# A change to a kernel

A Trainium2 kernel in raw Bass. Each change is traced through the code before it is run; then its result is given, and at the end why.

## The inputs

From the reference program:

~~~python
kernel_name = 'mk_gnn_ffn_d1_gnn_r8_6e23d5'
~~~

The reference program's inputs, by name, type and shape:

~~~text
x: float32 [6250, 256]
src: int32 [100000]
dst: int32 [100000]
edge_attr_256: float32 [100000, 256]
L0_gnn_W1: float32 [512, 256]
L0_gnn_b1: float32 [256]
L0_gnn_W2: float32 [256, 256]
L0_gnn_b2: float32 [256]
L0_gnn_W3: float32 [256, 256]
L0_gnn_b3: float32 [256]
L0_ffn_W_fx: float32 [256, 512]
L0_ffn_b_fx: float32 [512]
L0_ffn_W_x: float32 [256, 512]
L0_ffn_b_x: float32 [512]
L0_ffn_W_slice: float32 [64, 64]
L0_ffn_b_slice: float32 [64]
L0_ffn_W_q: float32 [64, 64]
L0_ffn_W_k: float32 [64, 64]
L0_ffn_W_v: float32 [64, 64]
L0_ffn_W_out: float32 [512, 256]
L0_ffn_b_out: float32 [256]
L0_ffn_temperature: float32 [1, 8, 1, 1]
~~~

## The kernel

This version passes the check below. Parts that the changes do not touch are left out, as marked.

~~~python
from contextlib import ExitStack
import concourse.bass as bass
from concourse import mybir
F32 = mybir.dt.float32
BF16 = mybir.dt.bfloat16
I32 = mybir.dt.int32
U16 = mybir.dt.uint16
ALU = mybir.AluOpType
ACT = mybir.ActivationFunctionType
AX = mybir.AxisListType
P = 128
UNROLL = 4
# ... lines 13 to 26 left out
def past(t, n):
    return not isinstance(t, int) or t >= n
def before(t, n):
    return not isinstance(t, int) or t < n
def sums_ahead(c, groups):
    if isinstance(c, int):
        return 2 * min(c, PAIRED) + CHUNK_GROUPS * max(0, c - PAIRED)
    return c * 2 if groups == 2 else c * CHUNK_GROUPS - 2 * PAIRED
def run_chunks(eng, step, peel_front, last_trip, total, apart=False):
# ... lines 36 to 38 left out
    for lo, hi, groups in loops if apart else [(peel_front, PAIRED // UNROLL, 2)]:
        with eng.Fori(lo, hi) as i:
# ... lines 41 to 44 left out
    with eng.Fori(PAIRED // UNROLL + 1, last_trip) as i:
# ... lines 46 to 49 left out
def run_steps(eng, step, total, peel_front, loop_trips):
    first = peel_front * UNROLL
    for t in range(first):
        step(t, t % UNROLL, t // UNROLL)
    with eng.Fori(peel_front, peel_front + loop_trips) as i:
        for s in range(UNROLL):
            step(i * UNROLL + s, s, i)
    for t in range((peel_front + loop_trips) * UNROLL, total):
        step(t, t % UNROLL, t // UNROLL)
def build(nc, x, dst, edges, w1, b1, w2, b2, w3, b3, w_fx, b_fx, w_x, b_x, w_slice, b_slice,
          w_q, w_k, w_v, w_out, b_out, temperature, out):
    N, F = x.shape
    E = edges.shape[0]
    KF = F // P
    H = temperature.shape[1]
    D, G = w_slice.shape
    S = H * G
    PAIRS = S // P
    TILES = -(-N // P)
# ... lines 69 to 74 left out
    CHUNK_EDGES = CHUNK_GROUPS * GROUP
    FULL_CHUNKS = E // CHUNK_EDGES
    TAIL_GROUPS = GROUPS - FULL_CHUNKS * CHUNK_GROUPS
    EDGE_TRIPS = FULL_CHUNKS // UNROLL
    PAIRED_TRIPS = PAIRED // UNROLL
    FEW = CHUNKS - PAIRED
    ALL_SUMS = 2 * PAIRED + CHUNK_GROUPS * (FULL_CHUNKS - PAIRED) + TAIL_GROUPS
    WIDE = 488
    WIDES = -(-(N + WINDOW) // WIDE)
    AGG = WIDE * WIDES
    CLEAR_A = KF * AGG * 5 // 8
    SCALE = float(D) ** -0.5
# ... lines 87 to 92 stand in the diff
        def sem(name):
            return ctx.enter_context(nc.semaphore(name))
        x_sb = sb("x_sb", [P, TILES, F])
        big = sb("big", [P, KF * AGG + KF * NPAD])
        agg = big[:, 0:KF * AGG].rearrange("p (h n) -> p h n", h=KF)
        h1x = big[:, KF * AGG:].rearrange("p (h n) -> p h n", h=KF)
# ... lines 99 to 102 left out
        ring_mem = sb("ring_mem", [P, UNROLL * CHUNK_GROUPS * ROWS_PER_PART * F])
# ... lines 104 to 107 left out
        h1_t = part(0, 1024).rearrange("p (m n) -> p m n", m=KF)
        h2_t = part(1024, 1024).rearrange("p (m n) -> p m n", m=KF)
        wfx_sb = part(2048, 1024).rearrange("p (k n) -> p k n", k=KF)
        wout_sb = part(3072, 1024).rearrange("p (j n) -> p j n", j=PAIRS)
        bout_bc = part(4096, 256)
        wqkv = part(4352, 384).rearrange("p (w n) -> p w n", w=3)
# ... lines 114 to 119 stand in the diff
        den = part(1024, 256)
        raw = part(1280, 256)
        tok = part(1536, 256)
        k_t = part(1792, 256)
        ones = part(7936, P // 2)
        att_mx = part(8000, 4)
# ... lines 126 to 131 left out
        stage = soft
# ... lines 133 to 136 left out
        wc = side[:, 0:1024].rearrange("p (k n) -> p k n", k=KF)
        c_bc = side[:, 1024:1536]
        w1b_sb = side[:, 1536:2048].rearrange("p (k n) -> p k n", k=KF)
        m_blk = side[:, 2048:3072].rearrange("p (j n) -> p j n", j=PAIRS)
        halves = side[:, 2048:3072].bitcast(U16).rearrange("p (b h n) -> p b h n", b=2, h=2)
# ... lines 142 to 144 left out
        xn = sb("xn", [P, UNROLL, F])
        xo = xn
        vw = xn[:, :, :]
        ln_t = sb("ln_t", [P, KF, 2 * P])
        w1a_sb = sb("w1a_sb", [P, KF, F])
# ... lines 150 to 158 left out
        ident = sb("ident", [P, P])
        iota_w = sb("iota_w", [P, WINDOW])
        rel = sb("rel", [P, CHUNKS, SUBTILES])
        base_i = xn[:, 2:4, :].rearrange("p b f -> p (b f)").bitcast(I32)
# ... lines 163 to 172 left out
        row_ok = sb("row_ok", [P, 1])
# ... lines 174 to 184 left out
        mx = sb("mx", [P, UNROLL, H])
        sm = sb("sm", [P, UNROLL, H])
        rc = sb("rc", [P, UNROLL, H])
# ... lines 188 to 193 left out
        ps = ctx.enter_context(nc.psum_tensor("ps", [P, 8, 512], F32))
# ... lines 195 to 226 left out
        h1x_ready = sem("h1x_ready")
        wx_ready = sem("wx_ready")
# ... lines 229 to 238 left out
        l2_psum = sem("l2_psum")
        h2_ready = sem("h2_ready")
        l3_psum = sem("l3_psum")
        x2_ready = sem("x2_ready")
# ... lines 243 to 246 left out
        rstd2_ready = sem("rstd2_ready")
        fold_v = sem("fold_v")
# ... lines 249 to 252 left out
        logits_ready = sem("logits_ready")
        biased = sem("biased")
        max_ready = sem("max_ready")
        shifted = sem("shifted")
        exp_ready = sem("exp_ready")
        total_ready = sem("total_ready")
        recip_ready = sem("recip_ready")
        sw_ready = sem("sw_ready")
        xn_used = sem("xn_used")
        split_ready = sem("split_ready")
        turned = [sem(f"turned{b}") for b in range(2)]
        sw_summed = sem("sw_summed")
# ... lines 265 to 268 left out
        att_clear = sem("att_clear")
# ... lines 270 to 277 left out
        def words(v):
            return v.bitcast(U16).rearrange("p (n h) -> p h n", h=2)
# ... lines 280 to 282 left out
        def _(sp):
            def chunk_rows(c, groups):
                rows = edges[bass.ds(c * CHUNK_EDGES, CHUNK_EDGES), :]
# ... lines 286 to 303 left out
            def chunk(c, s, i, groups):
# ... lines 305 to 332 left out
            sp.dma_start(w1b_sb, w1[F:2 * F, :].rearrange("(k p) n -> p k n", p=P)).then_inc(w1b_in, 16)
            for k in range(KF):
                sp.dma_start(wx[k], w_x[k * P:(k + 1) * P, :]).then_inc(fold_in, 16)
            sp.dma_start(b3_bc, b3.rearrange("(a n) -> a n", a=1).broadcast_to([P, F])).then_inc(b3_in, 16)
            sp.dma_start(bx_col, b_x.rearrange("(j p) -> p j", p=P), allow_slow_non_contiguous=True).then_inc(fold_in, 16)
            sp.dma_start(bsl_bc, b_slice.rearrange("(a g) -> a g", a=1).broadcast_to([P, G])).then_inc(fold_in, 16)
# ... lines 339 to 341 left out
            for hh in range(2):
                sp.dma_start(blk_s[hh * D:(hh + 1) * D, hh * G:(hh + 1) * G], w_slice).then_inc(fold_in, 16)
# ... lines 344 to 381 left out
            sp.dma_start(bout_bc, b_out.rearrange("(a n) -> a n", a=1).broadcast_to([P, F])).then_inc(late_in, 16)
# ... lines 383 to 387 left out
            def turn_tile(t, s, i):
                sp.wait_ge(split_ready, t + 1)
                sp.dma_start_transpose(sw_t[:, bass.ds(t, 1), :, :].rearrange("p t h (j n) -> p (t h j) n", n=P),
                                       halves[:, s % 2].rearrange("p h n -> p (h n)")).then_inc(turned[s % 2], 16)
            run_steps(sp, turn_tile, TILES, 1, MLP_CHUNKS - 1)
            def store(t, s, i):
# ... lines 394 to 397 left out
                elif isinstance(t, int) and t == TILES - 1:
                    sp.wait_ge(y_ready, TILES)
                    sp.dma_start(out[t * P:N, :], o_sb[0:LAST_ROWS, s, :]).then_inc(y_out[0], 16)
            run_steps(sp, store, TILES, 0, MLP_CHUNKS)
            sp.wait_ge(y_out[0], 16 * (MLP_CHUNKS + 1))
            sp.wait_ge(y_out[1], 16 * MLP_CHUNKS)
        @block.gpsimd
        def _(pool):
            pool.memset(zero[:, :], 0.0).then_inc(agg_clear, 1)
            pool.memset(dst_few[0:FEW, TAIL_GROUPS * GROUP:CHUNK_EDGES], 0).then_inc(dst_clear, 1)
            pool.memset(ident[:, :], 0.0).then_inc(consts, 1)
            pool.wait_ge(consts, 1)
            pool.affine_select(out=ident[:, :], in_=ident[:, :], compare_op=ALU.not_equal, fill=1.0, base=0,
# ... lines 411 to 422 left out
            def rstd(mv, dest, n, ready, tiles_ready, step_sem, done, count):
                pool.wait_ge(ready, tiles_ready)
                pool.tensor_tensor(var_e[:, 0:n], mv, eps[:, 0:n], ALU.add).then_inc(step_sem, 1)
                pool.wait_ge(step_sem, count)
                pool.tensor_tensor(dest, var_e[:, 0:n], half[:, 0:n], ALU.pow).then_inc(done, 1)
            def ln_pair(i, n):
                pool.wait_ge(mv1_ready, i * 2 + n)
                if past(i, 1):
                    pool.wait_ge(xn1_ready, i * 2)
                pool.tensor_tensor(var_e[:, 0:n], mv1[:, 0:n, 1], eps[:, 0:n], ALU.add)
                pool.tensor_tensor(shift1[:, 0:n], mv1[:, 0:n, 0], minus[:, 0:n], ALU.mult).then_inc(var1_ready, 1)
# ... lines 434 to 436 left out
                pool.tensor_tensor(shift1[:, 0:n], shift1[:, 0:n], rstd1[:, 0:n], ALU.mult).then_inc(rstd1_ready, 1)
            ln_pair(0, 2)
            with pool.Fori(1, EDGE_TRIPS) as i:
                ln_pair(i, 2)
            ln_pair(EDGE_TRIPS, 1)
# ... lines 442 to 445 left out
            def add_b3(i, n):
                pool.tensor_tensor(tiles_of(i * 4, n), tiles_of(i * 4, n),
                                   b3_bc.unsqueeze(1).broadcast_to([P, n, F]), ALU.add).then_inc(xb3_ready, 1)
            def rstd_chunk(i, n):
                rstd(mv4[:, 0:n, 1], rstd2[:, bass.ds(i * 4, n)], n, mv2_ready, i * 4 + n, var2_ready,
                     rstd2_ready, i + 1)
            add_b3(0, 4)
            add_b3(1, 4)
# ... lines 454 to 484 stand in the diff
            for blk in (q_blk, v_blk, a_blk):
                pool.memset(blk, 0.0).then_inc(att_clear, 1)
            pool.wait_ge(late_in, 16 * 10)
            pool.wait_ge(att_t, 11)
            def residual(t, s, i):
                if past(t, UNROLL):
                    pool.wait_ge(y_ready, t - UNROLL + 1)
                pool.tensor_tensor(xo[:, s, :], x_sb[:, bass.ds(t, 1), :].rearrange("p a f -> p (a f)"),
                                   bout_bc, ALU.add).then_inc(xo_ready, 1)
            run_steps(pool, residual, TILES, 1, MLP_CHUNKS - 1)
        @block.scalar
        def _(act):
            act.dma_start(w1a_sb[:, :, :], w1[0:F, :].rearrange("(k p) n -> p k n", p=P)).then_inc(mlp_in, 16)
# ... lines 498 to 500 left out
            act.activation(big[:, 0:CLEAR_A], zero[:, 0:1].broadcast_to([P, CLEAR_A]), ACT.Copy).then_inc(agg_clear, 1)
            act.wait_ge(mlp_in, 16 * 3)
            def norm_rows(i, n):
                act.wait_ge(rstd1_ready, i + 1)
                for a in range(n):
                    act.activation(xn[:, a, :], x_sb[:, bass.ds(i * 2 + a, 1), :].rearrange("p a f -> p (a f)"),
                                   ACT.Identity, bias=shift1[:, a:a + 1], scale=rstd1[:, a:a + 1]).then_inc(xn1_ready, 1)
            def copy_ln_t(i, n, bank):
                act.wait_ge(ln_tp, i + 1)
                act.activation(ln_t[:, :, 0:n * P], ps[:, bank, :].rearrange("p (k c) -> p k c", k=KF)[:, :, 0:n * P],
                               ACT.Copy).then_inc(ln_t_ready, 1)
            def copy_h1x(i, n, m, bank):
                act.wait_ge(h1x_psum, i * 2 + (m + 1))
                act.activation(h1x[:, m, bass.ds(i * 2 * P, n * P)], ps[:, bank, m * 256:m * 256 + n * P],
                               ACT.Identity, bias=b1_sb[:, m:m + 1]).then_inc(h1x_ready, 1)
            def evacuate(c, s, i, groups):
                cols = groups // 2 * F
                act.wait_ge(win_psum, c + 1)
                act.activation(win_sb[:, s % 2, 0:cols], ps[:, SUM_BANKS[s % 2], 0:cols], ACT.Copy).then_inc(win_ready, 1)
                if past(c, UNROLL):
# ... lines 521 to 527 left out
            run_chunks(act, evacuate, 1, EDGE_TRIPS, CHUNKS)
            norm_rows(EDGE_TRIPS, 1)
            copy_h1x(EDGE_TRIPS - 1, 2, 0, 5)
            copy_h1x(EDGE_TRIPS - 1, 2, 1, 4)
            act.wait_ge(fold_t, 1)
            for k in range(KF):
                act.activation(wx_t[:, k].rearrange("p j n -> p (j n)"), ps[:, k, :], ACT.Copy).then_inc(wx_ready, 1)
# ... lines 535 to 568 stand in the diff
            act.wait_ge(xn_used, TILES)
            act.activation(s_t[:, 1, :], ps[:, 5, :], ACT.Copy).then_inc(att_a, 1)
            act.wait_ge(biased, TILES)
            for b in range(2):
                act.wait_ge(turned[b], 16 * 2)
            merge_early(0)
            merge_early(1)
            act.wait_ge(att_clear, 4)
            act.wait_ge(att_p, 1)
            act.activation(q_blk[0:D, :, 0:G], ps[0:D, 0, 0:PAIRS * G].rearrange("p (j g) -> p j g", j=PAIRS),
                           ACT.Copy, scale=SCALE).then_inc(att_a, 1)
            act.wait_ge(att_p, 3)
            for hh in range(2):
                act.activation(v_blk[hh * D:(hh + 1) * D, :, hh * G:(hh + 1) * G],
                               ps[hh * D:(hh + 1) * D, 7, 0:PAIRS * G].rearrange("p (j g) -> p j g", j=PAIRS),
                               ACT.Copy).then_inc(att_a, 1)
            act.wait_ge(att_v, 11)
            act.activation(att, att, ACT.Exp).then_inc(att_a, 1)
            for b in range(2):
                act.wait_ge(att_t, 5 + b)
                act.activation(vw[:, 2 * b:2 * b + 2, :], ps[:, 4 + b, :].rearrange("p (j f) -> p j f", f=F),
                               ACT.Copy).then_inc(att_a, 1)
# ... lines 591 to 593 left out
            for j in (1, 3):
                act.wait_ge(att_t, 8 + j)
                act.activation(m_blk[:, j, :], ps[:, M_BANKS[j], 0:F], ACT.Copy, scale=att_rc[:, j:j + 1]).then_inc(att_a, 1)
            merge_early(2)
            merge_early(3)
            def stage_step(t, s, i):
                if not past(t, UNROLL):
                    return
                if past(t, 2 * UNROLL):
                    act.wait_ge(y_psum, t - UNROLL + 1)
                act.activation(words(stage[:, s, :]), sw_t[:, bass.ds(t, 1)].rearrange("p t h n -> p (t h) n"),
                               ACT.Copy).then_inc(staged, 1)
            act.wait_ge(att_t, 11)
            run_steps(act, stage_step, TILES, 2, MLP_CHUNKS - 2)
        @block.vector
        def _(dve):
# ... lines 610 to 614 left out
            def one_hot(c, b):
                where = rel[:, bass.ds(c, 1), :].rearrange("p c t -> p (c t)")
                shape = [P, SUBTILES, WINDOW]
                dve.tensor_tensor(hot[:, b], iota_w[:, :].unsqueeze(1).broadcast_to(shape),
                                  where.unsqueeze(2).broadcast_to(shape), ALU.is_equal).then_inc(hot_ready, 1)
            def relative(rows, base, ids, to):
                n = base.shape[1]
                of = ids[0:rows, :].rearrange("c (g e) -> c g e", g=n)
                dve.wait_ge(prep_v, then(dve.tensor_reduce(base, of, AX.X, ALU.min)))
                dve.wait_ge(prep_v, then(dve.tensor_scalar(base, base, 0.0, float(N), ALU.max, ALU.min)))
                for g in range(n):
                    made = then(dve.tensor_scalar(to[0:rows, :].rearrange("c (g e) -> c g e", g=n)[:, g, :], of[:, g, :],
                                                  base[:, g:g + 1], None, ALU.subtract))
                return made
            def into_table(c0, n, bank):
# ... lines 630 to 638 left out
            dve.tensor_scalar(row_ok[:, :], row_no[:, :], float(LAST_ROWS), None, ALU.is_lt).then_inc(groups_added, CREDIT)
# ... lines 640 to 658 left out
            def far_flag():
                dve.wait_ge(prep_t, 3)
                dve.wait_ge(prep_v, then(dve.tensor_reduce(far_col[0:1, 0:1], ps[0:1, 5, 0:P], AX.X, ALU.max)))
# ... lines 662 to 674 left out
            def chunk(c, s, i, groups):
# ... lines 676 to 680 left out
                if s == 0:
                    n_regs = min(UNROLL, CHUNKS - c) * groups if isinstance(c, int) else UNROLL * groups
# ... lines 683 to 685 left out
                for g in range(groups if before(c, FULL_CHUNKS) else TAIL_GROUPS):
                    dve.wait_ge(groups_added, sums_ahead(c, groups) + (CREDIT + g))
                    win = agg[:, :, bass.ds(base_of[s * groups + g], WINDOW)]
                    pair = ps[:, TURN_BANKS[s], (g // 2) * F:(g // 2 + 1) * F].rearrange("p (h n) -> p h n", h=KF)
                    dve.tensor_tensor(win, win, pair[:, :, (g % 2) * WINDOW:(g % 2 + 1) * WINDOW],
                                      ALU.add).then_inc(groups_added, 1)
                if isinstance(c, int) and c == UNROLL + 1:
                    far_flag()
                if before(c, FULL_CHUNKS - 1):
# ... lines 695 to 700 left out
                if isinstance(c, int) and c == FULL_CHUNKS - 2:
                    dve.wait_ge(x_tail_in, 16)
                    norm_stats(EDGE_TRIPS, 0)
                    dve.wait_ge(rstd1_ready, EDGE_TRIPS)
                    norm_sums(EDGE_TRIPS, 1)
            run_chunks(dve, chunk, 2, EDGE_TRIPS - 1, CHUNKS)
            with dve.If(far_reg[0] > 0):
                dve.wait_ge(groups_added, CREDIT + ALL_SUMS)
                dve.wait_ge(fold_t, 1)
                for n in range(512 // WINDOW):
                    dve.tensor_scalar(g_iota[:, n * WINDOW:(n + 1) * WINDOW], iota_w[:, :], float(n * WINDOW), None,
                                      ALU.add).then_inc(gen_v, 1)
# ... lines 713 to 715 left out
                def far_chunk(c, steps):
# ... lines 717 to 719 left out
                    dve.tensor_scalar(g_cov, rel[:, bass.ds(c, 1), :].rearrange("p c t -> p (c t)"),
                                      float(WINDOW), float(4 * AGG), ALU.is_lt, ALU.mult).then_inc(gen_v, 1)
                    dve.wait_ge(gen_v, ahead + 2)
                    dve.tensor_tensor(g_abs, g_abs, g_cov, ALU.add).then_inc(gen_v, 1)
                    for half_of, tiles in enumerate(steps):
                        for w in range(WIDES):
# ... lines 726 to 734 left out
                            last = dve.tensor_tensor(view, view, ps[:, 0:2, 0:WIDE], ALU.add)
                            last.then_inc(groups_added, 1)
                            dve.wait_ge(groups_added, c * (2 * WIDES) + (CREDIT + ALL_SUMS + turn + 1))
                    dve.memset(g_cov, 0.0).then_inc(gen_group, 1)
                with dve.Fori(0, FULL_CHUNKS) as c:
                    far_chunk(c, [range(0, UNROLL), range(UNROLL, SUBTILES)])
                far_chunk(FULL_CHUNKS, [range(0, UNROLL), range(UNROLL, UNROLL + ROWS_PER_PART)])
            def add_h1(i, cols, bank=0):
# ... lines 743 to 756 stand in the diff
                    dve.bn_stats(bn6[:, a, :], x_sb[:, bass.ds(i * 4 + a, 1), :].rearrange("p a f -> p (a f)")
                                 ).then_inc(bn2_done, 1)
                dve.wait_ge(bn2_done, i * 4 + n)
                dve.tensor_copy(carrier[:, :], bn6[:, 0, 0:1])
                for a in range(n):
                    dve.bn_aggr(mv4[:, a, :], bn6[:, a, :]).then_inc(mv2_ready, 1)
                dve.wait_ge(mv2_ready, i * 4 + n)
                dve.tensor_copy(mean2[:, bass.ds(i * 4, n)], mv4[:, 0:n, 0]).then_inc(mean2_ready, 1)
            def heads(v):
                return v.rearrange("p (h g) -> p h g", h=H)
            folded = [0]
            def fold_step(ins):
                ins.then_inc(fold_v, 1)
# ... lines 770 to 772 left out
            dve.wait_ge(fold_v, fold_step(dve.tensor_scalar(inv_temp, temp_bc, 0.1, 5.0, ALU.max, ALU.min)))
            fold_step(dve.reciprocal(inv_temp, inv_temp))
            fold_step(dve.tensor_copy(bx_rep, bx_col.unsqueeze(2).broadcast_to([P, PAIRS, P])))
            inv_all = inv_temp.unsqueeze(2).broadcast_to([P, H, G])
            dve.wait_ge(h1x_ready, 2 * EDGE_TRIPS)
            add_h1(0, 4 * P, bank=2)
            dve.wait_ge(l2_psum, 1)
            add_h1(1, 4 * P)
            dve.wait_ge(fold_t, 2)
            for k in range(KF):
                fold_step(dve.tensor_tensor(heads(wc[:, k, :]), heads(ps[:, 6 + k, :]), inv_all, ALU.mult))
            residual(0, 4)
            add_h1(2, 4 * P)
            dve.wait_ge(fold_t, 3)
            dve.wait_ge(fold_v, fold_step(dve.tensor_tensor(heads(c_bc), heads(ps[:, 6, :]),
# ... lines 788 to 839 stand in the diff
                n_att[0] += 1
                return n_att[0]
            def by_pair(v):
                return v.rearrange("p (j g) -> p j g", j=PAIRS)
            dve.wait_ge(s_half, 1)
# ... lines 845 to 847 left out
            att_step(dve.tensor_scalar(den, ps[:, 0, 0:PAIRS * G], EPS_NORM, None, ALU.add))
            n_raw = att_step(dve.tensor_tensor(by_pair(raw), by_pair(ps[:, 0, 0:PAIRS * G]),
                                               bfx_col.unsqueeze(2).broadcast_to([P, PAIRS, G]), ALU.mult))
            dve.wait_ge(att_v, n_raw)
            att_step(dve.reciprocal(den, den))
            for k in range(KF):
                dve.wait_ge(att_t, 2 + k)
                n = att_step(dve.tensor_tensor(raw, ps[:, 1 + k, 0:PAIRS * G], raw, ALU.add))
                dve.wait_ge(att_v, n)
            att_step(dve.tensor_tensor(tok, raw, den, ALU.mult))
            dve.wait_ge(att_clear, 4)
            dve.wait_ge(att_p, 1)
            att_step(dve.tensor_scalar(q_blk[D:P, :, G:P], by_pair(ps[D:P, 0, 0:PAIRS * G]), SCALE, None, ALU.mult))
            dve.wait_ge(att_p, 2)
            att_step(dve.tensor_copy(k_t, ps[:, 3, 0:PAIRS * G]))
            dve.wait_ge(att_t, 4)
            scores = by_pair(ps[:, 2, 0:PAIRS * G])
            n = att_step(dve.tensor_reduce(att_mx, scores, AX.X, ALU.max))
            dve.wait_ge(att_v, n)
            att_step(dve.tensor_tensor(by_pair(att), scores, att_mx.unsqueeze(2).broadcast_to([P, PAIRS, G]),
                                       ALU.subtract))
            dve.wait_ge(att_a, 5)
            n_sum = att_step(dve.tensor_reduce(att_sm, by_pair(att), AX.X, ALU.add))
            dve.wait_ge(att_t, 7)
            turned_att = ps[0:G, 6, :].rearrange("p (j n) -> p j n", j=PAIRS)
            for hh in (1, 0):
                att_step(dve.tensor_copy(a_blk[hh * G:(hh + 1) * G, :, hh * G:(hh + 1) * G],
                                         turned_att[:, :, hh * G:(hh + 1) * G]))
            dve.wait_ge(att_v, n_sum)
            n = att_step(dve.reciprocal(att_rc, att_sm))
# ... lines 878 to 880 left out
            for j in (0, 2):
                dve.wait_ge(att_t, 8 + j)
                att_step(dve.tensor_scalar(m_blk[:, j, :], ps[:, M_BANKS[j], 0:F], att_rc[:, j:j + 1], None, ALU.mult))
            def finish(t, s, i):
                dve.wait_ge(y_psum, t + 1)
                dve.wait_ge(xo_ready, t + 1)
                if past(t, UNROLL):
                    dve.wait_ge(y_out[s // 2], i * 16)
                dve.tensor_tensor(o_sb[:, s, :], ps[:, s, 0:F], xo[:, s, :], ALU.add).then_inc(y_ready, 1)
            run_steps(dve, finish, TILES, 1, MLP_CHUNKS - 1)
        @block.tensor
        def _(pe):
            mm = nc.tensor.matmul
            tr = nc.tensor.transpose
            pe.wait_ge(consts, 6)
            def keep_busy(times, blocks, bank):
                for _ in range(times):
                    mm(ps[:, bank, 0:blocks * P].rearrange("p (a n) -> p a n", n=P), lhsT=ident[:, :],
                       rhs=ident[:, :].unsqueeze(1).broadcast_to([P, blocks, P]), start=True, stop=True)
            def into_columns(rows, groups, of, bank):
                by_tile = of[0:rows, :].rearrange("c (g p k) -> c g k p", g=groups, p=P)
# ... lines 902 to 915 left out
            def far_row():
                tr(ps[0:1, 5, 0:P], far_one[:, 0:1], ident[:, :]).then_inc(prep_t, 1)
# ... lines 918 to 922 left out
            def window_sums(c, s, i, groups):
                pe.wait_ge(hot_ready, c + 1)
                pe.wait_ge(edge_in[s], i * 16 + (16 if before(c, FULL_CHUNKS) else 32))
# ... lines 926 to 940 left out
            def turn(c, s, groups):
# ... lines 942 to 944 left out
                for pair in range(groups // 2):
                    for h in range(KF):
                        cols = slice(pair * F + h * P, pair * F + (h + 1) * P)
                        last = tr(ps[:, TURN_BANKS[s], cols], win_sb[:, s % 2, cols], ident[:, :])
                last.then_inc(sums_ready, 1)
            def chunk(c, s, i, groups):
# ... lines 951 to 953 left out
                if past(c, UNROLL):
                    if isinstance(c, int) and c == UNROLL + 1:
                        pe.wait_ge(prep_v, 20)
                        pe.wait_ge(mlp_in, 16 * 3)
                    if isinstance(c, int) and c == UNROLL + 3:
# ... lines 959 to 961 left out
                    else:
                        first_layer_x(i - 1, 2, 0)
                        first_layer_x(i - 1, 2, 1, bank=4)
                turn(c - 1, s - 1, groups)
                turn(c, s, groups)
                if isinstance(c, int) and c == 3:
                    rest_of_table()
                if isinstance(c, int) and c == UNROLL + 1:
                    far_row()
                if isinstance(c, int) and c == UNROLL + 3:
                    pe.wait_ge(prep_v, 22)
                    far_reg.append(pe.value_load(far_i[0:1, 0:1], min_val=0, max_val=1))
            def ln_transposes(i, n, bank=4):
                pe.wait_ge(xn1_ready, i * 2 + n)
                for a in range(n):
                    for k in range(KF):
                        last = tr(ps[:, bank, k * 256 + a * P:k * 256 + (a + 1) * P], xn[:, a, k * P:(k + 1) * P],
                                  ident[:, :])
                last.then_inc(ln_tp, 1)
            def first_layer_x(i, n, m, bank=5):
                if m == 0:
                    pe.wait_ge(ln_t_ready, i + 1)
                for k in range(KF):
                    last = mm(ps[:, bank, m * 256:m * 256 + n * P], lhsT=w1a_sb[:, k, m * P:(m + 1) * P],
                              rhs=ln_t[:, k, 0:n * P], start=(k == 0), stop=(k == KF - 1))
                last.then_inc(h1x_psum, 1)
            run_chunks(pe, chunk, 2, EDGE_TRIPS, CHUNKS)
            first_layer_x(EDGE_TRIPS - 1, 2, 0)
            first_layer_x(EDGE_TRIPS - 1, 2, 1, bank=4)
            def fold_transposes():
                pe.wait_ge(fold_in, 16 * 7)
                pe.wait_ge(win_ready, CHUNKS)
                for k in range(KF):
                    for j in range(PAIRS):
                        last = tr(ps[:, k, j * P:(j + 1) * P], wx[k][:, j * P:(j + 1) * P], ident[:, :])
# ... lines 997 to 999 left out
            ln_transposes(EDGE_TRIPS, 1, bank=7)
            def far_chunk(c, steps):
                for half_of, tiles in enumerate(steps):
                    parts = P if len(tiles) == UNROLL else LAST_PARTS
                    pe.wait_ge(gen_e_in, c * 16 + (16 if len(steps[1]) == UNROLL else 32))
                    for w in range(WIDES):
                        made = half_of * WIDES * UNROLL + (w + 1) * len(tiles)
                        pe.wait_ge(gen_hot, c * (2 * WIDES * UNROLL) + made)
                        for h in range(KF):
                            for t in tiles:
                                last = mm(ps[:, h, 0:WIDE], lhsT=ring8[0:parts, 0, t, h * P:(h + 1) * P],
                                          rhs=g_hot[0:parts, t % UNROLL, 0:WIDE], start=(t == tiles[0]),
                                          stop=(t == tiles[-1]))
                        last.then_inc(gen_sums, 1)
            with pe.If(far_reg[0] > 0):
                with pe.Fori(0, FULL_CHUNKS) as c:
                    far_chunk(c, [range(0, UNROLL), range(UNROLL, SUBTILES)])
                far_chunk(FULL_CHUNKS, [range(0, UNROLL), range(UNROLL, UNROLL + ROWS_PER_PART)])
                pe.wait_ge(gen_group, CHUNKS + 1)
            pe.wait_ge(groups_added, CREDIT + ALL_SUMS)
            def layer1(i, cols, bank=0):
                for m in range(KF):
                    for k in range(KF):
                        last = mm(ps[:, bank + m, 0:cols], lhsT=w1b_sb[:, k, m * P:(m + 1) * P],
                                  rhs=agg[:, k, bass.ds(i * 4 * P, cols)], start=(k == 0), stop=(k == KF - 1))
                last.then_inc(l1_psum, 1)
            def layer2(i, cols, halves):
                pe.wait_ge(h1_ready, i + 1)
                for m in range(KF):
                    for k in range(KF):
# ... lines 1030 to 1042 stand in the diff
            l2_banks = [ps[:, 2 + m, :] for m in range(KF)]
            pe.wait_ge(w1b_in, 16)
            layer1(0, 4 * P, bank=2)
            for m in range(KF):
                first_layer_x(EDGE_TRIPS, 1, m, bank=5 + m)
            pe.wait_ge(wx_ready, KF)
            layer1(1, 4 * P)
            pe.wait_ge(w23_in, 32)
            layer2(0, 4 * P, l2_banks)
            pe.wait_ge(h1x_ready, 2 * (EDGE_TRIPS + 1))
            for j in range(PAIRS):
                for k in range(KF):
                    last = mm(ps[:, 6 + k, j * P:(j + 1) * P], lhsT=wx_t[:, k, j, :], rhs=blk_s, start=True, stop=True)
            last.then_inc(fold_t, 1)
            layer3(0, 4)
            layer2(1, 4 * P, l2_banks)
            layer1(2, 4 * P)
            pe.wait_ge(fold_v, 5)
            for j in range(PAIRS):
# ... lines 1062 to 1083 stand in the diff
                    elif isinstance(t, int) and t == TILES + 2:
                        last.then_inc(s_half, 1)
                if past(t, 3):
                    pe.wait_ge(sw_ready, t - 2)
                    token_sums(0)
                    if not (isinstance(t, int) and t == TILES - 1):
                        token_sums(1)
                if before(t, TILES):
# ... lines 1092 to 1111 stand in the diff
            by_head = sw_sum.rearrange("p (j h g) -> p h j g", j=PAIRS, h=2)
            for hh in range(2):
                last = mm(ps[hh * D:(hh + 1) * D, 0, 0:PAIRS * G].rearrange("p (j g) -> p j g", j=PAIRS),
                          lhsT=ones, rhs=by_head[:, hh], start=True, stop=True)
            last.then_inc(att_t, 1)
            for k in range(KF):
# ... lines 1118 to 1121 left out
                for j in range(PAIRS):
                    for hh in range(2):
                        cols = slice((2 * j + hh) * G, (2 * j + hh + 1) * G)
                        last = mm(ps[hh * D:(hh + 1) * D, 1 + k, j * G:(j + 1) * G], lhsT=wfx_sb[:, k, cols],
                                  rhs=s_t[:, k, cols], start=True, stop=True)
                last.then_inc(att_t, 1)
            pe.wait_ge(att_v, 7)
            for n, bank in enumerate((0, 3, 7)):
                mm(ps[:, bank, 0:PAIRS * G], lhsT=wqkv[:, n, :], rhs=tok, start=True, stop=True).then_inc(att_p, 1)
            pe.wait_ge(att_a, 2)
            pe.wait_ge(att_v, 9)
            for j in range(PAIRS):
                last = mm(ps[:, 2, j * G:(j + 1) * G], lhsT=q_blk[:, j, :], rhs=k_t[:, j * G:(j + 1) * G],
# ... lines 1135 to 1137 left out
            for j in range(PAIRS):
                last = mm(ps[:, 4 + j // 2, (j % 2) * F:(j % 2 + 1) * F], lhsT=v_blk[:, j, :], rhs=wout_sb[:, j, :],
# ... lines 1140 to 1143 left out
            for j in range(PAIRS):
                last = tr(ps[0:G, 6, j * P:(j + 1) * P], att[:, j * G:(j + 1) * G], ident[:, :])
            last.then_inc(att_t, 1)
            pe.wait_ge(att_v, 14)
            for j in range(PAIRS):
                if j % 2 == 0:
                    pe.wait_ge(att_a, 6 + j // 2)
                mm(ps[:, M_BANKS[j], 0:F], lhsT=a_blk[:, j, :], rhs=vw[:, j, :], start=True, stop=True).then_inc(att_t, 1)
            def project(t, s, i):
                pe.wait_ge(staged, t + 1)
                if past(t, UNROLL):
                    pe.wait_ge(y_ready, t - UNROLL + 1)
                for j in range(PAIRS):
                    if isinstance(t, int) and t == 0 and j % 2 == 0:
                        pe.wait_ge(att_v, 16 + j // 2)
                    if isinstance(t, int) and t == 0 and j % 2 == 1:
                        pe.wait_ge(att_a, 8 + j // 2)
                    rows = (stage if past(t, UNROLL) else early)[:, s, j * P:(j + 1) * P]
                    last = mm(ps[:, s, 0:F], lhsT=rows, rhs=m_blk[:, j, :],
                              start=(j == 0), stop=(j == PAIRS - 1))
                last.then_inc(y_psum, 1)
            run_steps(pe, project, TILES, 1, MLP_CHUNKS - 1)
# ... lines 1166 to 1179 left out
~~~

## The check

Each version is built for the chip and then run in the instruction-level simulator with its race detector on. The run must end, and the outputs must be finite and agree with the reference within bounds. A version can fail by a data race, a semaphore race, a deadlock, NaN or inf, wrong values, a read of memory that it has not written, or a refusal by the build. The simulator fills memory that was never written with NaN and refuses most reads of bytes that still belong to an earlier tile.

## Change 1, to the kernel above

~~~diff
--- before.py
+++ after.py
@@ -87,6 +87,7 @@
     assert F == KF * P and P == 2 * G and D == G and S == 512 and AGG >= N + WINDOW
     assert LAST_EDGES % ROWS_PER_PART == 0 and 2 * EDGE_TRIPS == TILES - 1
     MLP_CHUNKS = (TILES - 1) // 4
+    LATE_ROWS = [(0, MLP_CHUNKS - 2, 4), (1, MLP_CHUNKS - 1, 4), (5, MLP_CHUNKS, 1)]
     with ExitStack() as ctx:
         def sb(name, shape, dt=F32):
             return ctx.enter_context(nc.sbuf_tensor(name, shape, dt))
@@ -114,6 +115,8 @@
         bfx_col = part(4736, 4)
         sw_sum = part(4864, 512)
         soft = part(5376, 2048).rearrange("p (b n) -> p b n", b=UNROLL)
+        def weights(s):
+            return soft[:, (s + 2) % UNROLL, :]
         xn_t = part(7424, 512).rearrange("p (b k n) -> p b k n", b=2, k=KF)
         b3_bc = sw_sum[:, 0:F]
         s_t = part(0, 1024).rearrange("p (k n) -> p k n", k=KF)
@@ -454,31 +457,29 @@
             pool.wait_ge(l1_psum, 1)
             pool.memset(wqkv, 0.0).then_inc(late_clear, 1)
             rstd_chunk(0, 4)
-            with pool.Fori(1, MLP_CHUNKS - 1) as i:
+            with pool.Fori(1, MLP_CHUNKS - 2) as i:
                 add_b3(i + 1, 4)
                 pool.wait_ge(rstd2_ready, i)
                 rstd_chunk(i, 4)
+            add_b3(MLP_CHUNKS - 1, 4)
             add_b3(MLP_CHUNKS, 1)
-            pool.wait_ge(rstd2_ready, MLP_CHUNKS - 1)
-            rstd_chunk(MLP_CHUNKS - 1, 4)
             pool.wait_ge(xb3_ready, MLP_CHUNKS + 1)
             pool.memset(sw_sum, 0.0).then_inc(sw_summed, 1)
             def soft_step(t, s, i):
                 if before(t, TILES):
                     pool.wait_ge(max_ready, t + 1)
-                    v = soft[:, s, :].rearrange("p (h g) -> p h g", h=H)
+                    v = weights(s).rearrange("p (h g) -> p h g", h=H)
                     pool.tensor_tensor(v, v, mx[:, s, :].unsqueeze(2).broadcast_to([P, H, G]),
                                        ALU.subtract).then_inc(shifted, 1)
-                if isinstance(t, int) and t == 0:
-                    pool.wait_ge(rstd2_ready, MLP_CHUNKS)
-                    rstd_chunk(MLP_CHUNKS, 1)
-                    pool.wait_ge(fold_v, 7)
-                    pool.memset(ones, 1.0).then_inc(att_clear, 1)
+                for at, chunk, n in LATE_ROWS:
+                    if isinstance(t, int) and t == at:
+                        pool.wait_ge(rstd2_ready, chunk)
+                        rstd_chunk(chunk, n)
                 if past(t, 1) and before(t, TILES + 1):
                     pool.wait_ge(sw_ready, t)
                     pool.wait_ge(sw_summed, t)
-                    pool.tensor_tensor(sw_sum, sw_sum, soft[:, (s - 1) % UNROLL, :], ALU.add).then_inc(sw_summed, 1)
-            run_steps(pool, soft_step, TILES + 1, 1, (TILES - 1) // UNROLL - 1)
+                    pool.tensor_tensor(sw_sum, sw_sum, weights(s - 1), ALU.add).then_inc(sw_summed, 1)
+            run_steps(pool, soft_step, TILES + 1, 2, (TILES - 1) // UNROLL - 2)
             pool.wait_ge(xn_used, TILES)
             pool.wait_ge(split_ready, TILES)
             pool.wait_ge(sw_summed, TILES + 1)
@@ -535,34 +536,47 @@
             copy_ln_t(EDGE_TRIPS, 1, 7)
             copy_h1x(EDGE_TRIPS, 1, 0, 5)
             copy_h1x(EDGE_TRIPS, 1, 1, 6)
-            def relus(i, cols, halves):
+            def relu_one(i, cols):
                 act.wait_ge(h1_sum, i + 1)
                 act.activation(h1_t[:, :, 0:cols], h1_t[:, :, 0:cols], ACT.Relu).then_inc(h1_ready, 1)
+            def relu_two(i, cols, halves):
                 act.wait_ge(l2_psum, i + 1)
                 for m in range(KF):
                     act.activation(h2_t[:, m, 0:cols], halves[m], ACT.Relu,
                                    bias=b2_sb[:, m:m + 1]).then_inc(h2_ready, 1)
-            with act.Fori(0, MLP_CHUNKS) as i:
-                relus(i, 4 * P, [ps[:, 2 + m, :] for m in range(KF)])
+            l2_banks = [ps[:, 2 + m, :] for m in range(KF)]
+            with act.Fori(0, MLP_CHUNKS - 1) as i:
+                relu_one(i, 4 * P)
+                relu_two(i, 4 * P, l2_banks)
             def copy_xn_t(t, b):
                 act.wait_ge(tp_ready, t + 1)
-                act.activation(xn_t[:, b], ps[:, 2 + b, 0:2 * P].rearrange("p (k n) -> p k n", k=KF),
+                bank = 7 if isinstance(t, int) and t < 2 else 2 + b
+                act.activation(xn_t[:, b], ps[:, bank, 0:2 * P].rearrange("p (k n) -> p k n", k=KF),
                                ACT.Copy).then_inc(xn_t_ready, 1)
+            def exponents(t, s):
+                act.wait_ge(shifted, t + 1)
+                act.activation(weights(s), weights(s), ACT.Exp).then_inc(exp_ready, 1)
             def soft_step(t, s, i):
                 if past(t, 2):
                     act.wait_ge(sw_ready, t - 1)
                     if past(t, 4):
                         act.wait_ge(turned[s % 2], (i * 2 + s // 2 - 1) * 16)
-                    act.activation(halves[:, s % 2], words(soft[:, (s - 2) % UNROLL, :]), ACT.Copy).then_inc(split_ready, 1)
-                if before(t, TILES - 1):
-                    if past(t, 1):
-                        act.wait_ge(logits_ready, t)
+                    act.activation(halves[:, s % 2], words(weights(s - 2)), ACT.Copy).then_inc(split_ready, 1)
+                if before(t, TILES - 1) and past(t, 2):
+                    act.wait_ge(logits_ready, t)
                     copy_xn_t(t + 1, (s + 1) % 2)
-                if before(t, TILES):
-                    act.wait_ge(shifted, t + 1)
-                    act.activation(soft[:, s, :], soft[:, s, :], ACT.Exp).then_inc(exp_ready, 1)
+                if before(t, TILES) and past(t, 2):
+                    exponents(t, s)
             copy_xn_t(0, 0)
-            relus(MLP_CHUNKS, P, [ps[:, 3, m * P:(m + 1) * P] for m in range(KF)])
+            relu_one(MLP_CHUNKS - 1, 4 * P)
+            copy_xn_t(1, 1)
+            exponents(0, 0)
+            relu_two(MLP_CHUNKS - 1, 4 * P, l2_banks)
+            relu_one(MLP_CHUNKS, P)
+            act.wait_ge(logits_ready, 1)
+            copy_xn_t(2, 0)
+            exponents(1, 1)
+            relu_two(MLP_CHUNKS, P, [ps[:, 3, m * P:(m + 1) * P] for m in range(KF)])
             run_steps(act, soft_step, TILES + 2, 2, (TILES - 1) // UNROLL - 2)
             def merge_early(t):
                 act.activation(words(early[:, t, :]), sw_t[:, t], ACT.Copy).then_inc(staged, 1)
@@ -743,14 +757,15 @@
                 dve.wait_ge(l1_psum, i + 1)
                 dve.tensor_tensor(h1_t[:, :, 0:cols], ps[:, bank:bank + 2, 0:cols], h1x[:, :, bass.ds(i * 4 * P, cols)],
                                   ALU.add).then_inc(h1_sum, 1)
-            def residual(i, n):
+            def residual(i, n, found=None):
+                if found is None:
+                    found = ps[:, 4:6, :].rearrange("p b (t f) -> p (b t) f", f=F)[:, 0:n, :]
                 if past(i, 1):
                     dve.wait_ge(var2_ready, i)
                 dve.wait_ge(xb3_ready, i + 1)
                 dve.wait_ge(l3_psum, i + 1)
                 rows = tiles_of(i * 4, n)
-                dve.tensor_tensor(rows, rows, ps[:, 4:6, :].rearrange("p b (t f) -> p (b t) f", f=F)[:, 0:n, :],
-                                  ALU.add).then_inc(x2_ready, 1)
+                dve.tensor_tensor(rows, rows, found, ALU.add).then_inc(x2_ready, 1)
                 dve.wait_ge(consts, 6)
                 dve.wait_ge(x2_ready, i + 1)
                 for a in range(n):
@@ -788,52 +803,70 @@
                                                             bsl_bc.unsqueeze(1).broadcast_to([P, H, G]), ALU.add)))
             fold_step(dve.tensor_tensor(heads(c_bc), heads(c_bc), inv_all, ALU.mult))
             residual(1, 4)
-            with dve.Fori(2, MLP_CHUNKS - 1) as i:
+            with dve.Fori(2, MLP_CHUNKS - 2) as i:
                 add_h1(i + 1, 4 * P)
                 residual(i, 4)
-            dve.wait_ge(h1x_ready, 2 * (EDGE_TRIPS + 1))
-            add_h1(MLP_CHUNKS, P)
             def normalise(t, s):
                 if past(t, UNROLL):
                     dve.wait_ge(xn_used, t - UNROLL + 1)
                 dve.tensor_scalar(xn[:, s, :], x_sb[:, bass.ds(t, 1), :].rearrange("p a f -> p (a f)"),
                                   mean2[:, bass.ds(t, 1)], rstd2[:, bass.ds(t, 1)], ALU.subtract, ALU.mult
                                   ).then_inc(xn2_ready, 1)
+            def shares(t, s):
+                dve.wait_ge(logits_ready, t + 1)
+                if past(t, UNROLL):
+                    dve.wait_ge(split_ready, t - UNROLL + 1)
+                    dve.wait_ge(xn_used, t - UNROLL + 1)
+                    dve.wait_ge(sw_summed, t - UNROLL + 2)
+                if isinstance(t, int) and t == 2:
+                    dve.wait_ge(l2_psum, MLP_CHUNKS + 1)
+                if isinstance(t, int) and t == 3:
+                    dve.wait_ge(l3_psum, MLP_CHUNKS + 1)
+                bank = 6 if isinstance(t, int) and t < 2 else s % 2
+                dve.tensor_tensor(weights(s), ps[:, bank, :], c_bc, ALU.add).then_inc(biased, 1)
+                dve.wait_ge(biased, t + 1)
+                dve.tensor_reduce(mx[:, s, :], heads(weights(s)), AX.X, ALU.max).then_inc(max_ready, 1)
+            def scaled(t, s):
+                dve.wait_ge(exp_ready, t + 1)
+                dve.tensor_reduce(sm[:, s, :], heads(weights(s)), AX.X, ALU.add).then_inc(total_ready, 1)
+                dve.wait_ge(total_ready, t + 1)
+                dve.reciprocal(rc[:, s, :], sm[:, s, :]).then_inc(recip_ready, 1)
+                dve.wait_ge(recip_ready, t + 1)
+                out, by = heads(weights(s)), rc[:, s, :].unsqueeze(2).broadcast_to([P, H, G])
+                if isinstance(t, int) and t == TILES - 1:
+                    dve.scalar_tensor_tensor(out, out, row_ok[:, 0:1], by, ALU.mult, ALU.mult).then_inc(sw_ready, 1)
+                else:
+                    dve.tensor_tensor(out, out, by, ALU.mult).then_inc(sw_ready, 1)
             def soft_step(t, s, i):
-                if isinstance(t, int) and t == 1:
-                    residual(MLP_CHUNKS, 1)
-                if isinstance(t, int) and t == 3:
-                    dve.wait_ge(rstd2_ready, MLP_CHUNKS + 1)
-                if past(t, 1) and before(t, TILES - 1):
+                if not past(t, 3):
+                    return
+                if before(t, TILES - 1):
                     normalise(t + 1, (s + 1) % UNROLL)
                 if before(t, TILES):
-                    dve.wait_ge(logits_ready, t + 1)
-                    if past(t, UNROLL):
-                        dve.wait_ge(split_ready, t - UNROLL + 1)
-                        dve.wait_ge(xn_used, t - UNROLL + 1)
-                        dve.wait_ge(sw_summed, t - UNROLL + 2)
-                    dve.tensor_tensor(soft[:, s, :], ps[:, s % 2, :], c_bc, ALU.add).then_inc(biased, 1)
-                    dve.wait_ge(biased, t + 1)
-                    dve.tensor_reduce(mx[:, s, :], heads(soft[:, s, :]), AX.X, ALU.max).then_inc(max_ready, 1)
-                if past(t, 1):
-                    r = (s - 1) % UNROLL
-                    dve.wait_ge(exp_ready, t)
-                    dve.tensor_reduce(sm[:, r, :], heads(soft[:, r, :]), AX.X, ALU.add).then_inc(total_ready, 1)
-                    dve.wait_ge(total_ready, t)
-                    dve.reciprocal(rc[:, r, :], sm[:, r, :]).then_inc(recip_ready, 1)
-                    dve.wait_ge(recip_ready, t)
-                    out, by = heads(soft[:, r, :]), rc[:, r, :].unsqueeze(2).broadcast_to([P, H, G])
-                    if isinstance(t, int) and t == TILES:
-                        dve.scalar_tensor_tensor(out, out, row_ok[:, 0:1], by, ALU.mult, ALU.mult).then_inc(sw_ready, 1)
-                    else:
-                        dve.tensor_tensor(out, out, by, ALU.mult).then_inc(sw_ready, 1)
-            dve.wait_ge(rstd2_ready, MLP_CHUNKS - 1)
+                    shares(t, s)
+                scaled(t - 1, (s - 1) % UNROLL)
+                if isinstance(t, int) and t == 5:
+                    residual(MLP_CHUNKS, 1, ps[:, 7:8, 0:F])
+                if isinstance(t, int) and t == 7:
+                    dve.wait_ge(rstd2_ready, MLP_CHUNKS + 1)
+            dve.wait_ge(rstd2_ready, MLP_CHUNKS - 3)
             dve.wait_ge(fold_t, 3)
             normalise(0, 0)
+            add_h1(MLP_CHUNKS - 1, 4 * P)
             normalise(1, 1)
+            dve.wait_ge(fold_v, 7)
+            shares(0, 0)
+            residual(MLP_CHUNKS - 2, 4)
+            scaled(0, 0)
+            dve.wait_ge(h1x_ready, 2 * (EDGE_TRIPS + 1))
+            add_h1(MLP_CHUNKS, P)
+            normalise(2, 2)
+            shares(1, 1)
+            normalise(3, 3)
             residual(MLP_CHUNKS - 1, 4)
-            dve.wait_ge(fold_v, 7)
-            run_steps(dve, soft_step, TILES + 1, 1, (TILES - 1) // UNROLL - 1)
+            shares(2, 2)
+            scaled(1, 1)
+            run_steps(dve, soft_step, TILES + 1, 2, (TILES - 1) // UNROLL - 2)
             n_att = [0]
             def att_step(ins):
                 ins.then_inc(att_v, 1)
@@ -1030,13 +1063,13 @@
                         last = mm(halves[m], lhsT=w2_sb[:, k, m * P:(m + 1) * P],
                                   rhs=h1_t[:, k, 0:cols], start=(k == 0), stop=(k == KF - 1))
                 last.then_inc(l2_psum, 1)
-            def layer3(i, n):
+            def layer3(i, n, bank=4):
                 pe.wait_ge(h2_ready, i * 2 + 2)
                 if past(i, 1):
                     pe.wait_ge(x2_ready, i)
                 for a in range(n):
                     for k in range(KF):
-                        last = mm(ps[:, 4 + a // 2, (a % 2) * F:(a % 2 + 1) * F],
+                        last = mm(ps[:, bank + a // 2, (a % 2) * F:(a % 2 + 1) * F],
                                   lhsT=h2_t[:, k, a * P:(a + 1) * P], rhs=w3_sb[:, k, :],
                                   start=(k == 0), stop=(k == KF - 1))
                 last.then_inc(l3_psum, 1)
@@ -1062,22 +1095,20 @@
                 last = mm(ps[:, 6, j * P:(j + 1) * P], lhsT=bx_rep[:, j, :], rhs=blk_s, start=True, stop=True)
             last.then_inc(fold_t, 1)
             layer3(1, 4)
-            with pe.Fori(2, MLP_CHUNKS - 1) as i:
+            with pe.Fori(2, MLP_CHUNKS - 2) as i:
                 layer2(i, 4 * P, l2_banks)
                 layer1(i + 1, 4 * P)
                 layer3(i, 4)
-            layer2(MLP_CHUNKS - 1, 4 * P, l2_banks)
-            layer1(MLP_CHUNKS, P)
-            layer3(MLP_CHUNKS - 1, 4)
             def tp_rows(t, s):
                 pe.wait_ge(xn2_ready, t + 1)
+                bank = 7 if isinstance(t, int) and t < 2 else 2 + s % 2
                 for k in range(KF):
-                    last = tr(ps[:, 2 + s % 2, k * P:(k + 1) * P], xn[:, s, k * P:(k + 1) * P], ident[:, :])
+                    last = tr(ps[:, bank, k * P:(k + 1) * P], xn[:, s, k * P:(k + 1) * P], ident[:, :])
                 last.then_inc(tp_ready, 1)
             def soft_step(t, s, i):
                 r = (s - 3) % UNROLL
                 def token_sums(k):
-                    last = mm(ps[:, 4 + k, :], lhsT=xn[:, r, k * P:(k + 1) * P], rhs=soft[:, r, :],
+                    last = mm(ps[:, 4 + k, :], lhsT=xn[:, r, k * P:(k + 1) * P], rhs=weights(r),
                               start=isinstance(t, int) and t == 3, stop=isinstance(t, int) and t == TILES + 2)
                     if k == KF - 1:
                         last.then_inc(xn_used, 1)
@@ -1092,20 +1123,37 @@
                     pe.wait_ge(xn_t_ready, t + 1)
                     if past(t, 2):
                         pe.wait_ge(biased, t - 1)
+                    bank = 6 if isinstance(t, int) and t < 2 else s % 2
+                    if isinstance(t, int) and t == 1:
+                        pe.wait_ge(biased, 1)
                     for k in range(KF):
-                        last = mm(ps[:, s % 2, :], lhsT=xn_t[:, s % 2, k, :], rhs=wc[:, k, :],
+                        last = mm(ps[:, bank, :], lhsT=xn_t[:, s % 2, k, :], rhs=wc[:, k, :],
                                   start=(k == 0), stop=(k == KF - 1))
                     last.then_inc(logits_ready, 1)
                 if isinstance(t, int) and t == TILES - 1:
                     token_sums(1)
-                if isinstance(t, int) and t == 0:
-                    layer3(MLP_CHUNKS, 1)
-                if before(t, TILES - 1):
+                if isinstance(t, int) and t == 2:
+                    layer3(MLP_CHUNKS, 1, bank=7)
+                if before(t, TILES - 1) and past(t, 2):
                     tp_rows(t + 1, (s + 1) % UNROLL)
+            layer2(MLP_CHUNKS - 2, 4 * P, l2_banks)
             tp_rows(0, 0)
+            layer1(MLP_CHUNKS - 1, 4 * P)
+            pe.wait_ge(fold_v, 7)
+            soft_step(0, 0, 0)
+            tp_rows(1, 1)
+            layer3(MLP_CHUNKS - 2, 4)
+            layer2(MLP_CHUNKS - 1, 4 * P, l2_banks)
+            layer1(MLP_CHUNKS, P)
+            soft_step(1, 1, 0)
+            pe.wait_ge(h2_ready, 2 * MLP_CHUNKS)
+            tp_rows(2, 2)
+            layer3(MLP_CHUNKS - 1, 4)
             layer2(MLP_CHUNKS, P, [ps[:, 3, m * P:(m + 1) * P] for m in range(KF)])
-            pe.wait_ge(fold_v, 7)
-            run_steps(pe, soft_step, TILES + 3, 2, (TILES - 1) // UNROLL - 2)
+            def later_step(t, s, i):
+                if past(t, 2):
+                    soft_step(t, s, i)
+            run_steps(pe, later_step, TILES + 3, 2, (TILES - 1) // UNROLL - 2)
             pe.wait_ge(late_in, 16 * 10)
             pe.wait_ge(att_clear, 1)
             pe.wait_ge(sw_summed, TILES + 1)
~~~

### Trace

1. Inventory in diff order.
 - `LATE_ROWS` is new: chunks MC-2, MC-1 and MC (MC = MLP_CHUNKS) at pool steps 0, 1 and 5.
 - `weights(s)` rotates the `soft` slots by two.
 - Pool: the `Fori` ends one chunk earlier, `rstd_chunk` calls move into `soft_step`, and `soft_step` peels two trips. The t == 0 block with `pool.wait_ge(fold_v, 7)` and `pool.memset(ones, 1.0).then_inc(att_clear, 1)` goes.
 - Act: `relus` splits into `relu_one` and `relu_two`; `copy_xn_t` uses bank 7 for t < 2; steps 0 and 1 are hand-placed.
 - DVE: `residual` takes `found`; `shares` and `scaled` are split out, with hand order before step 3.
 - PE: `layer3` takes `bank`; `tp_rows` uses bank 7 and logits use bank 6 for t < 2; steps 0 and 1 are hand-placed.

2. Slot rotation. `(s + 2) % UNROLL` gives tiles 0, 1, 2, 3 the slots 2, 3, 0, 1. Writer `shares`, reader `exponents`, pool's shift and sum, PE's `token_sums` and act's split all go through `weights`. `weights(s - 1)` at s = 0 is (0-1+2)%4 = 1, which is `weights(3)`. The names agree. What else lives in slots 0 and 1 is in left-out lines; `shares` waits `l2_psum` MC+1 at t = 2 and `l3_psum` MC+1 at t = 3. Slots 2 and 3 are preceded by `dve.wait_ge(fold_v, 7)`.

3. Is `fold_v` 7 reachable? Fold steps: clamp 1, reciprocal 2, `bx_rep` 3, `wc` 4 and 5, `c_bc` 6 and 7. All come before the DVE loop, so the waits pass.

4. PSUM banks 6 and 7. `tp_rows(0)` writes bank 7, last read by the fold of `ps[:, 6 + k, :]` at k = 1; PE passed `pe.wait_ge(fold_v, 5)` first. `soft_step(0)` writes bank 6 after `fold_v` 7, past the last fold read. `tp_rows(1)` overwrites bank 7 after `xn_t_ready` 1, so act's copy is complete. Logits 1 reuse bank 6 after `biased` 1. `layer3(MC, 1, bank=7)` follows `xn_t_ready` 2 in `soft_step(1)`. Each reuse has a completion wait.

5. Banks 0 to 5. `tp_rows(2)` writes bank 2 after `h2_ready` 2·MC, so `relu_two(MC-1)` has read banks 2 and 3. `layer2(MC)` writes bank 3 after the same wait. Logits 2 write bank 0, which held `layer1(MC)`; `layer2(MC)` waited `h1_ready` MC+1, behind `add_h1(MC)`. `tp_rows(3)` writes bank 3 after `layer3(MC)` waited `h2_ready` 2·MC+2. `token_sums` at t = 3 take banks 4 and 5 after `x2_ready` MC. The Trainium skill's PSUM page wants two engines on one bank and quadrant ordered by a semaphore; these lines do it.

6. Does the new interleaving knot? DVE: `normalise(0)`, `add_h1(MC-1)` on `l1_psum` MC, which PE gives after `tp_rows(0)`. `normalise(1)`, then `shares(0)` on `logits_ready` 1, needing `xn_t_ready` 1 from act's first copy. `residual(MC-2)` wants `var2_ready` MC-2: chunks 0 to MC-3 come from the shortened `Fori(1, MC-2)`, exactly MC-2 of them. `l3_psum` MC-1 comes after `tp_rows(1)`, already fed. `scaled(0)` wants `exp_ready` 1: act's `copy_xn_t(1)` then `exponents(0)`, after pool's shift 1. It moves.

7. Next stretch. `add_h1(MC)` wants `l1_psum` MC+1, behind `layer2(MC-1)`, which wants `h1_ready` MC; act gave it before `copy_xn_t(1)`. `shares(1)` needs logits 2. `residual(MC-1)` wants `var2_ready` MC-1: pool at t = 0 does chunk MC-2 on `mv2_ready` 4(MC-1), given by `residual(MC-2)`. `l3_psum` MC follows `tp_rows(2)`, fed by `normalise(2)`. `shares(2)` needs `l2_psum` MC+1 and logits 3; act's `copy_xn_t(2)` waits only `logits_ready` 1. `scaled(1)` needs shift 2, which pool issues before chunk MC-1 at t = 1. No cycle.

8. Steps 3, 5 and 7. At t = 3 `normalise(4)` waits `xn_used` 1; PE does it at its t = 3 on `sw_ready` 1, from `scaled(0)`. At t = 5 pool's `rstd_chunk(MC, 1)` waits `mv2_ready` 4·MC+1 after shifting tile 5; DVE reaches `residual(MC, 1, ...)` after `scaled(4)`, needing nothing later from pool. `var2_ready` MC came at pool's t = 1. At t = 7 `rstd2_ready` MC+1 follows. A middle trip such as t = 8 uses `exp_ready` 8 in `scaled(7)`, as its counters give.

9. The removed block. Of its two parts, `rstd_chunk(MC, 1)` returns through `LATE_ROWS`. Does the `ones` memset return? No added line holds `ones` or `att_clear`. The remaining printed increments are `for blk in (q_blk, v_blk, a_blk): pool.memset(blk, 0.0).then_inc(att_clear, 1)`, three in all.

10. Waits on that semaphore: `pe.wait_ge(att_clear, 1)`, `act.wait_ge(att_clear, 4)` and `dve.wait_ge(att_clear, 4)`. Before the change the count was 1 + 3 = 4, exactly the waits' target. Now it stops at 3. A fourth increment in a left-out line would have made five earlier, so the printed lines point to none.

11. What is met on the way? PE's wait for 1 passes at the `q_blk` clear, and the matmul with `lhsT=ones` reads `part(7936, 64)`. If `part` slices `ring_mem`, those columns hold earlier edge or fold bytes; the definition of `part` is left out. That gives bad norms in `den`, not by itself a stop.

12. Follow the hang. DVE issues `tok`, then stops at `att_clear` 4. Act stops at its own wait for 4, before copying `q_blk[0:D]`. PE needs `pe.wait_ge(att_a, 2)` and `pe.wait_ge(att_v, 9)`: act has given `att_a` 1 only, and DVE's ninth step lies behind its wait. Pool, after the three clears, waits `att_t` 11, which PE cannot reach. Nothing left can raise `att_clear`.

13. Weighing. The pipeline rework holds at the banks and counts traced. The lost memset also leaves `ones` unset, but finite garbage would show only in an output that is never produced. The missing fourth increment is certain on every schedule: a deadlock is forecast, with act and DVE waiting for `att_clear` 4. The lesser risk is NaN from stale `ones`.

Verdict before the run: it deadlocks (chance of passing: 3 in 100).

### Result

The version deadlocked.

~~~text
DeadlockException: Deadlock detected!
simulate(): machine quiescent with 9 timeline(s) still parked — deadlock:
  The program has branches, so an instruction said to be still to come may never run.
  Core 0: DVE is stuck at I-3249 (EventSemaphore, just before kernel.py:893): att_clear (Sem178) is 3 and must be >= 4. Everything found on this core that adds to it has run; PL I-694 (Memset, kernel.py:487) is the last in program order.
  Core 0: ACT is stuck at I-1110 (EventSemaphore, just before kernel.py:592): att_clear (Sem178) is 3 and must be >= 4. Everything found on this core that adds to it has run; PL I-694 (Memset, kernel.py:487) is the last in program order.
  Core 0: SP is stuck at I-4837 (FusedRegOps, just before kernel.py:399): y_ready (Sem184) is 0 and must be >= 2. DVE I-3273 (TensorTensor, kernel.py:922) would add 1, but comes 14 instructions after I-3249, where DVE is stuck; 8 more instructions would add to it.
  Core 0: PE is stuck at I-4691 (EventSemaphore, just before kernel.py:1182): att_a (Sem175) is 1 and must be >= 2. ACT I-1111 (Activation, kernel.py:592) would add 1, but comes 1 instruction after I-1110, where ACT is stuck; 7 more instructions would add to it.
  Core 0: PL is stuck at I-697 (TensorTensor, kernel.py:493): att_t (Sem176) is 3 and must be >= 11. PE I-4695 (Matmult, kernel.py:1182) would add 1, but comes 4
~~~

## Trying a fix

Steps 9, 10 and 12 found it: the dropped `ones` memset was the fourth `att_clear` increment. DVE and ACT park at 3 against 4; PE's `att_a` 1, PL's `att_t` 3 and SP's `y_ready` 0 follow. The memset must return before the block clears, after chunk MLP_CHUNKS as before.

~~~diff
--- before.py
+++ after.py
@@ -476,4 +476,7 @@
                         pool.wait_ge(rstd2_ready, chunk)
                         rstd_chunk(chunk, n)
+                if isinstance(t, int) and t == 5:
+                    pool.wait_ge(fold_v, 7)
+                    pool.memset(ones, 1.0).then_inc(att_clear, 1)
                 if past(t, 1) and before(t, TILES + 1):
                     pool.wait_ge(sw_ready, t)
~~~

Step 5 is peeled, so the memset runs once and `att_clear` reaches 1 + 3 = 4, with `ones` set before PE's wait for 1. It stays behind `rstd_chunk(MLP_CHUNKS, 1)`, the old order against earlier users of those columns, and `fold_v` 7 is already reached. The remaining risk is a fault in the attention or output phase, or a wrong value, that the deadlock hid; the traced banks and counts make that small. Chance of passing: 90 in 100.

The patched version passed the check.

The run confirms that the count closes, with no race or wrong value; it was not run on a chip. The patch cures the fault and keeps the rework whole. "The memset must return before the block clears, after chunk MLP_CHUNKS" is half true: PE's wait for 1 needs the first, but no printed line needs the second. Right after the `sw_sum` memset, with its wait for `fold_v` 7, is another place the printed lines allow. At step 5 that wait adds no order, since `max_ready` 1 comes from `shares(0)`, which follows DVE's own wait for `fold_v` 7. Which earlier tiles share the columns of `ones` stands partly in left-out lines, so the try's reason for the old order rests on them.

## Why change 1 failed

A wait above the sum of all increments never ends; that is arithmetic in the code. Before the change, the memset in pool's step 0 supplied the first increment, so PE's wait for 1 also meant that `ones` was written. On a chip the wait would not end either: the Trainium skill's "Debugging Trainium Hangs" page lists unsatisfiable semaphore waits as a cause of hangs. That was not run.

The trace in hindsight. Steps 9, 10 and 12 decided it.

Step 6 says "chunks 0 to MC-3 come from the shortened `Fori(1, MC-2)`"; the loop gives chunks 1 to MC-3, that is MC-3 of them, and `rstd_chunk(0, 4)` before it gives the first. The total MC-2 stands.

Step 7 says `copy_xn_t(2)` "waits only `logits_ready` 1"; it also waits `tp_ready` 3, and `relu_one(MLP_CHUNKS, P)` before it waits `h1_sum` MC+1. Both are met.

Step 10's total of four and step 11's stale `ones` rested partly on left-out lines. The results settle the count. They do not show what `ones` held in the failing version; the patched version writes `ones` again.

To carry over. When a change rebuilds a step function and drops a conditional block from it, list every increment and write in that block, then re-add the increments of each semaphore against its highest remaining wait.
